# A change to a kernel

A Trainium2 kernel in raw Bass. Each change is traced through the code before it is run; then its result is given, and at the end why.

## The inputs

From the reference program:

~~~python
kernel_name = 'mk_flamingo_gated_d1_seqx_r4_f5d297'
~~~

The reference program's inputs, by name, type and shape:

~~~text
x: float32 [4, 512, 512]
ctx_512: float32 [4, 512, 128]
g_xattn: float32 [1]
g_ffn: float32 [1]
L0_xattn_W: float32 [1, 256]
L0_xattn_b: float32 [1]
L0_ffn_w1: float32 [1408, 512]
L0_ffn_w2: float32 [1408, 512]
L0_ffn_w3: float32 [512, 1408]
~~~

## The kernel

This version passes the check below. Parts that the changes do not touch are left out, as marked.

~~~python
import math
from contextlib import ExitStack
import concourse.bass as bass
from concourse import mybir
ALU = mybir.AluOpType
ACT = mybir.ActivationFunctionType
F32 = mybir.dt.float32
F16 = mybir.dt.float16
AX_X = mybir.AxisListType.X
P = 128
BANK = 512
LN_EPS = 1e-5
RMS_EPS = 1e-6
QUANT_EPS = 1e-5
QMAX = 127.0
TINY = float(2.0 ** -24)
HUGE = float(2.0 ** 24)
def flamingo_gated_ffn(nc, x, ctx_in, g_xattn, g_ffn, W, b, w1, w2, w3, out):
    B, N, D = x.shape
    DC = ctx_in.shape[2]
    H = w1.shape[0]
    T = B * N // P
    TB = N // P
    KD = D // P
    KH = H // P
    CHUNKS = [(c, min(c + BANK, H)) for c in range(0, H, BANK)]
    WCOUNT = float(H * D)
# ... lines 28 to 32 left out
    sj_rows = nc.dram_tensor("sj_rows", (B, N), F32, kind="Internal").ap()
    w_t = [w1.rearrange("(t p) d -> p t d", p=P), w2.rearrange("(t p) d -> p t d", p=P),
           w3.rearrange("(t p) h -> p t h", p=P)]
    UNITS = [(0, 1), (1, 2), (2, 4), (4, 6), (6, 8), (8, 10), (10, 12), (12, 14), (14, 16)]
    UNIT = [u for u, (lo, hi) in enumerate(UNITS) for _ in range(lo, hi)]
    BY_PE = 2
    XQ = 4
    XT = 8
    GATES = 4
    HS = 4
    HQ = 3
    HT = 4
    OUTS = 3
    BY_DVE = T - 2
    HGROUPS = [(0, 2), (2, 4), (4, 6), (6, 8), (8, 10), (10, 12), (12, 14), (14, 15), (15, 16)]
    SGROUPS = [(0, 1), (1, 2), (2, 4), (4, 8), (8, 12), (12, 16)]
    SGROUP = [n for n, (lo, hi) in enumerate(SGROUPS) for _ in range(lo, hi)]
    MGROUPS = [(0, 4), (4, 8), (8, 12), (12, 16)]
    MGROUP = [n for n, (lo, hi) in enumerate(MGROUPS) for _ in range(lo, hi)]
    HGROUP = [n for n, (lo, hi) in enumerate(HGROUPS) for _ in range(lo, hi)]
    AFFINE_ACT = [3, 4, 6]
    AFFINE_DVE = [7]
    W3_FACTOR = 1.0 / QMAX * HUGE
    PIECES = [[(0, 3), (3, 6), (6, 9), (9, 11)], [(0, 3), (3, 6), (6, 9), (9, 11)],
              [(0, 1), (1, 2), (2, 3), (3, 4)]]
    ABS_ACT = [[(0, 0, 3), (1, 5, 6), (2, 6, 8), (3, 10, 11)], [(1, 3, 6), (2, 6, 9), (3, 9, 11)], [(0, 0, 1), (1, 1, 2), (3, 3, 4)]]
    ABS_DVE = [[(1, 3, 5), (2, 8, 9), (3, 9, 10)], [(0, 0, 3)], [(2, 2, 3)]]
    NABS = 8
    GROUPS = [(j, min(j + 2, KH)) for j in range(0, KH, 2)]
    NG = len(GROUPS)
    CONV_DVE = [[], [0, 5], []]
    CONV_ACT = [[], [1], []]
    CONV_POOL = [[], [2, 3, 4], [0, 1, 2, 3]]
    ROWS_ACT = [0, 4, 5, 8, 9]
    ROWS_DVE = [1, 2, 3, 6, 7, 10]
    DIRECT = [0]
    PRODUCTS = 2
    LATE = [n for n in range(B) if n >= PRODUCTS]
    HALF = D // 2
    OUT_DVE = [[], [0, 5]]
    OUT_ACT = [[], [1, 2, 3, 4]]
    def affines(units, n):
        return len([i for i in range(n) if UNIT[i] in units])
    def count(lists, w, last):
        return sum(len(lists[i]) for i in range(w)) + len([g for g in lists[w] if g <= last])
    es = ExitStack()
    with es:
        def sb(name, shape, dt=F32):
            return es.enter_context(nc.sbuf_tensor(name, shape, dt))
        def sem(name):
            return es.enter_context(nc.semaphore(name))
        ident16 = sb("ident16", [P, P], F16)
# ... lines 85 to 102 left out
        xqT = sb("xqT", [P, XT, KD, P], F16)
# ... lines 104 to 108 left out
        raw = [raw_room[:, :].rearrange("p (t d) -> p t d", d=D), raw2[:, 0:KH * D].rearrange("p (t d) -> p t d", d=D),
               raw3[:, :].rearrange("p (t h) -> p t h", h=H)]
        w1T = sb("w1T", [P, KD, H], F16)
        w2T = sb("w2T", [P, KD, H], F16)
        w3T = sb("w3T", [P, KD, KH, P], F16)
        wT = [w1T, w2T]
        hq = sb("hq", [P, HQ, H], F16)
        hqT = sb("hqT", [P, HT, KH, P], F16)
        w3q = sb("w3q", [P, KD, H], F16)
        w2q = hqT[:, :, :, :].rearrange("p s k c -> p (s k c)").rearrange("p (t d) -> p t d", d=D)
# ... lines 119 to 154 left out
        w_step = sb("w_step", [P, 3])
        w_deq = sb("w_deq", [P, 2, 1])
        w_scale = sb("w_scale", [P, 3])
        w3_deq = sb("w3_deq", [P, 1])
        ps = es.enter_context(nc.psum_tensor("ps", [P, 8 * BANK], F32))
        ps_gate = ps[:, 0:3 * BANK]
        ps_up = ps[:, 3 * BANK:6 * BANK]
        ps_y = [ps[:, 6 * BANK:7 * BANK], ps[:, 7 * BANK:8 * BANK]]
        ps_w16 = [ps[:, (3 + i) * BANK:(4 + i) * BANK].bitcast(F16) for i in range(3)]
        ps_rows = [ps[:, i * BANK:(i + 1) * BANK] for i in range(6)]
        ps_last = [ps_y[(T - 1) % 2][:, 0:HALF], ps[:, 0:HALF]]
        ps_x16 = ps_y[0].bitcast(F16)[:, BANK:2 * BANK]
        SUMS = 8
        SCORES = SUMS + 3 * NABS
        X_FLOOR = QUANT_EPS * math.sqrt(RMS_EPS * LN_EPS)
        H_FLOOR = QUANT_EPS * math.sqrt(RMS_EPS)
        X_SQUARE = math.sqrt((1.0 + RMS_EPS) / D)
        X_EPS = math.sqrt(RMS_EPS * LN_EPS) / X_SQUARE
        H_SQUARE = math.sqrt(1.0 / H)
        H_EPS = math.sqrt(RMS_EPS) / H_SQUARE
# ... lines 175 to 202 left out
        w_factored = sem("w_factored")
        w_q_pool = sem("w_q_pool")
        w_q_dve = sem("w_q_dve")
        w_q_act = sem("w_q_act")
        rows_ps = sem("rows_ps")
        rows_act = sem("rows_act")
        rows_dve = sem("rows_dve")
        w1_clip = sem("w1_clip")
        wT_ps = sem("wT_ps")
        wT_act = sem("wT_act")
        wT_dve = sem("wT_dve")
        w3_clip = sem("w3_clip")
        w3_in = [sem(f"w3_in{r}") for r in range(KD)]
        bn_done = sem("bn_done")
# ... lines 217 to 252 left out
        block = es.enter_context(nc.Block())
        def rows_by(rows, n):
            return len([t for t in rows if t < n])
        def transposed_w(w, n):
            lo, hi = GROUPS[n]
            bank = ps_w16[(w * NG + n) % 3]
            return (wT[w][:, :, lo * P:hi * P],
                    bank[:, 0:(hi - lo) * KD * P].rearrange("p (k c) -> p k c", k=KD))
        @block.sync
        def _(sp):
            def load_x(i):
                sp.dma_start(c_all[:, i, 0:D], x_t[i]).then_inc(x_in[i], 16)
            def load_w(w, k):
                lo, hi = PIECES[w][k]
                sp.dma_start(raw[w][:, lo:hi, :], w_t[w][:, lo:hi, :]).then_inc(w_in[w][k], 16)
            def load_ctx(n):
                if n == B - 1:
                    sp.wait_ge(w_q_pool, count(CONV_POOL, 2, 0))
                sp.dma_start(ctx_sb[n], ctx_t[n]).then_inc(ctx_ld[n], 16)
            def load_w_wide():
                sp.dma_start(w_wide[:, :, :].rearrange("p u d -> p (u d)"), W.broadcast_to([P, 2 * DC])).then_inc(w_wide_in, 16)
            def store_sj(n):
                sp.wait_ge(scores_sb, n + 1)
                sp.dma_start(sj_rows[n].rearrange("(p t) -> p t", p=P),
                             s_half[:, n, 1, :]).then_inc(sj_stored[n - PRODUCTS], 16)
            def spread_sj(n):
                sp.wait_ge(sj_stored[n - PRODUCTS], 16)
                sp.dma_start(sj_wide[:, n - len(DIRECT), :],
                             sj_rows[n:n + 1].broadcast_to([P, N])).then_inc(sj_in[n - PRODUCTS], 16)
            def turn_w3(r):
                sp.wait_ge(w3_clip, r + 1)
                sp.dma_start_transpose(w3T[:, r, :, :], w3q[:, r, :]).then_inc(w3_in[r], 16)
            def turn_x(i):
                sp.wait_ge(xq_done, i + 1)
                if i >= XT:
                    sp.wait_ge(up_ps, i - XT + 1)
                sp.dma_start_transpose(xqT[:, i % XT, :, :], xq[:, i % XQ, :]).then_inc(xT_in[i % XQ], 16)
            def turn_h(t):
                if t == T - 1:
                    sp.wait_ge(hq_last, 1)
                else:
                    sp.wait_ge(hq_done, t + 1)
                if t == 0:
                    sp.wait_ge(wT_ps, NG)
                if t == 2:
                    sp.wait_ge(s_summed, len(LATE))
                if t >= HT:
                    sp.wait_ge(y_ps, t - HT + 1)
                sp.dma_start_transpose(hqT[:, t % HT, :, :], hq[:, t % HQ, :]).then_inc(hT_in[t % HQ], 16)
            def store(t):
                sp.wait_ge(out_done[t % OUTS], t // OUTS + 1)
                sp.dma_start(out_t[t], out_ring[:, t % OUTS, :]).then_inc(out_st[t % OUTS], 16)
            def store_half(n):
                t = T - 1
                c = slice(n * HALF, (n + 1) * HALF)
                sp.wait_ge(out_done[t % OUTS], t // OUTS + 1 + n)
                sp.dma_start(out_t[t][:, c], out_ring[:, t % OUTS, c]).then_inc(out_st[t % OUTS], 16)
            load_ctx(0)
            load_x(0)
# ... lines 312 to 320 left out
            load_w(1, 3)
            load_x(2)
            load_x(3)
            load_w(2, 0)
            load_w(2, 1)
            load_w(2, 2)
            load_w(2, 3)
            load_x(4)
            load_x(5)
            load_w_wide()
            load_ctx(2)
            load_x(6)
# ... lines 333 to 397 left out
            for s in range(OUTS):
                sp.wait_ge(out_st[s], 16 * (len(range(s, T, OUTS)) + ((T - 1) % OUTS == s)))
        @block.gpsimd
        def _(pool):
            g = nc.gpsimd
            chain = [0]
            def link(ins):
                chain[0] += 1
                ins.then_inc(smalls_p, 1)
                pool.wait_ge(smalls_p, chain[0])
# ... lines 408 to 415 left out
            g.memset(c_all[:, :, D + 1:D + 2], X_EPS).then_inc(consts, 1)
            link(g.memset(minus_half[:, :], -0.5))
            def hidden_floors():
                pool.wait_ge(wT_ps, NG)
                g.memset(hid[:, :, H:H + 1], H_FLOOR)
                g.memset(hid[:, :, H + 1:H + 2], H_EPS).then_inc(floors, 1)
            def slopes_x(n):
                lo, hi = SGROUPS[n]
                c = slice(lo, hi)
                pool.wait_ge(stats1, hi)
                link(g.tensor_scalar(ln1_ve[:, c], ln1[:, c, 1], LN_EPS, None, ALU.add))
                link(g.tensor_tensor(ln1_r[:, c], ln1_ve[:, c], minus_half[:, 0:hi - lo], ALU.pow))
                if n == 0:
                    pool.wait_ge(t_ready, 1)
                link(g.tensor_scalar(slope[:, c], ln1_r[:, c], t04[:, 0:1], 1.0, ALU.mult, ALU.add))
                g.tensor_tensor(slope_mean[:, c], slope[:, c], ln1[:, c, 0], ALU.mult).then_inc(slopes, 1)
            def mean_x(n):
                lo, hi = MGROUPS[n]
                c = slice(lo, hi)
                pool.wait_ge(stats1, hi)
                pool.wait_ge(th_negs, n + 1)
                g.tensor_tensor(x1_mean[:, c], ln1[:, c, 0], th_neg[:, c], ALU.subtract).then_inc(x_means, 1)
            def affine_x(i):
                pool.wait_ge(icepts, UNIT[i] + 1)
                g.tensor_scalar(c_all[:, i, 0:D], c_all[:, i, 0:D], slope[:, i:i + 1], icept[:, i:i + 1], ALU.mult,
                                ALU.add).then_inc(affine_pool, 1)
            def step_x(u):
                lo, hi = UNITS[u]
                c = slice(lo, hi)
                pool.wait_ge(x_sq_done, hi)
                pool.wait_ge(x_topped, u + 1)
                link(g.tensor_tensor(rnorm[:, c], x1_sq[:, c], minus_half[:, 0:hi - lo], ALU.pow))
                g.tensor_tensor(x_step[:, 0, c], x_top[:, c], rnorm[:, c], ALU.mult).then_inc(x_stepped, 1)
            def dequant_gate(u):
                lo, hi = UNITS[u]
                pool.wait_ge(w_factored, 1)
                pool.wait_ge(x_stepped, u + 1)
                g.tensor_scalar(deq[:, 0, lo:hi], x_step[:, 0, lo:hi], w_deq[:, 0, :], None, ALU.mult).then_inc(dequants, 1)
            def dequant_up(u):
                lo, hi = UNITS[u]
                pool.wait_ge(w_factored, 2)
                pool.wait_ge(x_stepped, u + 1)
                g.tensor_scalar(deq[:, 1, lo:hi], x_step[:, 0, lo:hi], w_deq[:, 1, :], None,
                                ALU.mult).then_inc(dequant_up_0, 1)
            def dequant_x(u):
                lo, hi = UNITS[u]
                pool.wait_ge(w_factored, 2)
                pool.wait_ge(x_stepped, u + 1)
                g.tensor_tensor(deq[:, :, lo:hi], x_step[:, :, lo:hi].broadcast_to([P, 2, hi - lo]),
                                w_deq[:, :, :].broadcast_to([P, 2, hi - lo]), ALU.mult).then_inc(dequants, 1)
            def quant_x(i):
                pool.wait_ge(x_scaled, UNIT[i] + 1)
                if BY_PE <= i - XQ:
                    pool.wait_ge(xT_in[i % XQ], 16 * ((i - XQ - BY_PE) // XQ + 1))
                elif i >= XQ:
                    pool.wait_ge(xT_ps, i - XQ + 1)
                g.tensor_scalar(xq[:, i % XQ, :], c_all[:, i, 0:D], x_scale[:, i:i + 1], QMAX * TINY, ALU.mult,
                                ALU.mult).then_inc(xq_done, 1)
            def add_mean(i):
                pool.wait_ge(xq_done, i + 1)
                pool.wait_ge(x_sq_done, i + 1)
                pool.wait_ge(x_topped, UNIT[i] + 1)
                pool.wait_ge(x_means, MGROUP[i] + 1)
                g.tensor_scalar(c_all[:, i, 0:D], c_all[:, i, 0:D], x1_mean[:, i:i + 1], 1.0, ALU.add,
                                ALU.mult).then_inc(x1_done, 1)
            def conv_w(w, n):
                pool.wait_ge(w_scaled, w + 1)
                if w < 2:
                    lo, hi = GROUPS[n]
                    g.tensor_scalar(w2q[:, lo:hi, :], raw[w][:, lo:hi, :], w_scale[:, w:w + 1], TINY, ALU.mult,
                                    ALU.min).then_inc(w_q_pool, 1)
                else:
                    g.tensor_scalar(w3q[:, n, :], raw[2][:, n, :], w_scale[:, 2:3], 1.0, ALU.mult,
                                    ALU.mult).then_inc(w_q_pool, 1)
            def ctx_product(n):
                if n == PRODUCTS:
                    pool.wait_ge(w_wide_in, 16)
                    pool.wait_ge(wT_ps, NG)
                else:
                    pool.wait_ge(s_summed, n - PRODUCTS)
                pool.wait_ge(ctx_ld[n], 16)
                g.tensor_tensor(ctx_w[:, :, :, :], ctx_sb[n].rearrange("p (u t) d -> p u t d", u=1).broadcast_to([P, 2, TB, DC]),
                                w_wide[:, :, :].rearrange("p u (t d) -> p u t d", t=1).broadcast_to([P, 2, TB, DC]),
                                ALU.mult).then_inc(ctx_times_w, 1)
            def quant_h(t):
                pool.wait_ge(h_scaled, t + 1)
                if t == 0:
                    pool.wait_ge(ct_ps, PRODUCTS)
                if t >= HQ:
                    pool.wait_ge(hT_in[t % HQ], 16 * (t // HQ))
                g.tensor_scalar(hq[:, t % HQ, :], hid[:, t % HS, 0:H], h_scale[:, t:t + 1], QMAX * TINY, ALU.mult,
                                ALU.mult).then_inc(hq_done, 1)
            def dequant_h(n):
                lo, hi = HGROUPS[n]
                c = slice(lo, hi)
                pool.wait_ge(h_sq_done, hi)
                pool.wait_ge(h_topped, hi)
                if n == 0:
                    pool.wait_ge(w_factored, 3)
                link(g.tensor_tensor(h_r[:, c], h_sq[:, c], minus_half[:, 0:hi - lo], ALU.pow))
                link(g.tensor_tensor(h_step[:, c], h_top[:, c], h_r[:, c], ALU.mult))
                g.tensor_scalar(h_deq[:, c], h_step[:, c], w3_deq[:, 0:1], None, ALU.mult).then_inc(h_deq_done, 1)
            def add_x(t):
                pool.wait_ge(y_out, t + 1)
                o = out_ring[:, t % OUTS, :]
                g.tensor_tensor(o, o, c_all[:, t, 0:D], ALU.add).then_inc(out_done[t % OUTS], 1)
# ... lines 522 to 620 left out
        def _(act):
            s = nc.scalar
            def sum_w(w, k):
                piece, lo, hi = ABS_ACT[w][k]
                n = sum(len(a) for a in ABS_ACT[:w]) + k
                if n >= 2:
                    act.wait_ge(w_abs_act, n - 1)
                act.wait_ge(w_in[w][piece], 16)
                v = raw[w][:, lo:hi, :]
                j = junk[:, n % 2, 0:(hi - lo) * v.shape[2]].rearrange("p (t d) -> p t d", t=hi - lo)
                s.activation(j, v, ACT.Abs, accum_out=w_abs[:, w, k:k + 1]).then_inc(w_abs_act, 1)
            def evac_w(w, n):
                act.wait_ge(wT_ps, n + 1)
                dst, src = transposed_w(w, n)
                s.activation(dst, src, ACT.Sign).then_inc(wT_act, 1)
            def evac_rows(t):
                act.wait_ge(w_scaled, 1)
                act.wait_ge(rows_ps, t + 1)
                s.activation(w1T[:, :, t * P:(t + 1) * P], ps_rows[t % 6].rearrange("p (k c) -> p k c", k=KD), ACT.Copy,
                             scale=w_scale[:, 0:1]).then_inc(rows_act, 1)
            def conv_w(w, n):
                act.wait_ge(w_scaled, w + 1)
                lo, hi = GROUPS[n]
                s.activation(w2q[:, lo:hi, :], raw[w][:, lo:hi, :], ACT.Copy, scale=w_scale[:, w:w + 1]).then_inc(w_q_act, 1)
            def ctx_out(n):
                act.wait_ge(ct_ps, n + 1)
                s.activation(ctxT[:, n % OUTS, :], ps_y[1], ACT.Copy).then_inc(ct_sb[n], 1)
            def th_neg_x(n):
                lo, hi = MGROUPS[n]
                if n == 0:
                    act.wait_ge(t_ready, 1)
                act.wait_ge(tanh_done, hi)
                s.activation(th_neg[:, lo:hi], th_sum[:, lo:hi], ACT.Identity, bias=t03_all[:, 0:1],
                             scale=t03_neg[:, 0:1]).then_inc(th_negs, 1)
            def affine_x(i):
                act.wait_ge(slopes, SGROUP[i] + 1)
                act.wait_ge(icepts, UNIT[i] + 1)
                s.activation(c_all[:, i, 0:D], c_all[:, i, 0:D], ACT.Identity, bias=icept[:, i:i + 1],
                             scale=slope[:, i:i + 1]).then_inc(affine_act, 1)
            def scores_out(n):
                act.wait_ge(sj_ps, n + 1)
                s.activation(sj_wide[:, n - len(DIRECT), :].rearrange("p (c k) -> p c k", k=TB),
                             ps_y[1].rearrange("p (k c) -> p c k", k=TB), ACT.Copy).then_inc(sj_sb, 1)
            def score(i):
                if i >= 4:
                    act.wait_ge(made, UNIT[i - 4] + 1)
                n = i // TB
                act.wait_ge(scores_sb, n + 1)
                if n in DIRECT:
                    act.wait_ge(sj_ps, n + 1)
                    s.activation(th_ring[:, i % 4, :].rearrange("p (c k) -> p c k", k=TB),
                                 ps_y[1].rearrange("p (k c) -> p c k", k=TB), ACT.Tanh, bias=s_half[:, n, 0, i % TB:i % TB + 1],
                                 accum_out=th_sum[:, i:i + 1]).then_inc(tanh_done, 1)
                else:
                    if n in LATE:
                        act.wait_ge(sj_in[n - PRODUCTS], 16)
                    else:
                        act.wait_ge(sj_sb, n + 1 - len(DIRECT))
                    s.activation(th_ring[:, i % 4, :], sj_wide[:, n - len(DIRECT), :], ACT.Tanh, bias=s_half[:, n, 0, i % TB:i % TB + 1],
                                 accum_out=th_sum[:, i:i + 1]).then_inc(tanh_done, 1)
            def square_x(i):
                act.wait_ge(made, UNIT[i] + 1)
                if i >= 2:
                    act.wait_ge(x_sq_done, i - 1)
                if i == 0:
                    act.wait_ge(consts, 4)
                s.activation(junk_x[:, i % 2, :], c_all[:, i, 0:D + 2], ACT.Square, scale=X_SQUARE,
                             accum_out=x1_sq[:, i:i + 1]).then_inc(x_sq_done, 1)
            def evac_x(i):
                act.wait_ge(xT_ps, i + 1)
                s.activation(xqT[:, i % XT, :, :], ps_x16[:, 0:D].rearrange("p (k c) -> p k c", k=KD),
                             ACT.Copy).then_inc(xT_sb, 1)
            def silu(t):
                act.wait_ge(dequants, UNIT[t] + 1)
                if t >= GATES:
                    act.wait_ge(h_done, t - GATES + 1)
                act.wait_ge(gate_ps, t + 1)
                s.activation(gate[:, t % GATES, :], ps_gate[:, 0:H], ACT.Silu,
                             scale=deq[:, 0, t:t + 1]).then_inc(silu_done, 1)
            def square_h(t):
                act.wait_ge(h_done, t + 1)
                if t >= 2:
                    act.wait_ge(h_sq_done, t - 1)
                else:
                    act.wait_ge(w_abs_act, sum(len(a) for a in ABS_ACT))
                if t == 0:
                    act.wait_ge(floors, 1)
                s.activation(junk[:, t % 2, 0:H + 2], hid[:, t % HS, 0:H + 2], ACT.Square, scale=H_SQUARE,
                             accum_out=h_sq[:, t:t + 1]).then_inc(h_sq_done, 1)
            def finish(t):
                act.wait_ge(h_deq_done, HGROUP[t] + 1)
                act.wait_ge(x_means, MGROUP[t] + 1)
                if t >= OUTS:
                    act.wait_ge(out_st[t % OUTS], 16 * (t // OUTS))
                elif t == 2:
                    act.wait_ge(s_summed, 1)
                act.wait_ge(y_ps, t + 1)
                s.activation(out_ring[:, t % OUTS, :], ps_y[t % 2], ACT.Identity, bias=x1_mean[:, t:t + 1],
                             scale=h_deq[:, t:t + 1]).then_inc(y_out, 1)
            for lo, src in [(0, W), (2 * DC, g_xattn.rearrange("(o a) -> o a", o=1)),
                            (2 * DC + 1, g_ffn.rearrange("(o a) -> o a", o=1)),
                            (2 * DC + 2, b.rearrange("(o a) -> o a", o=1))]:
                act.dma_start(row[0:1, lo:lo + src.shape[1]], src).then_inc(row_in, 16)
            act.wait_ge(consts, 1)
            s.activation(junk_x[:, 1, 0:1], ones[:, 0:1], ACT.Silu).then_inc(gates_th, 1)
            def gates():
                act.wait_ge(spread_sb, 1)
                act.wait_ge(gates_th, 1)
                s.activation(t_cols[:, :], g_cols, ACT.Tanh).then_inc(gates_th, 1)
# ... lines 730 to 748 left out
            scores_out(1)
            evac_rows(8)
            evac_rows(9)
            sum_w(2, 0)
            evac_x(1)
            sum_w(2, 1)
            square_x(1)
            conv_w(1, 1)
            evac_w(1, 1)
            sum_w(2, 2)
            evac_w(1, 2)
            evac_w(1, 3)
            evac_w(1, 4)
            th_neg_x(0)
            silu(0)
            score(4)
            score(5)
            square_x(2)
            silu(1)
# ... lines 768 to 844 left out
        def _(dve):
            v = nc.vector
            chain = [0]
            def link(ins):
                chain[0] += 1
                ins.then_inc(smalls_v, 1)
                dve.wait_ge(smalls_v, chain[0])
            def spread_out():
                dve.wait_ge(spread_ps, 1)
                v.tensor_scalar(b_quarter[:, :], ps_y[0][:, 2:3], 0.25, None, ALU.mult)
                v.tensor_copy(spread[:, :], ps_y[0][:, 0:5]).then_inc(spread_sb, 1)
            def gate_factors():
                dve.wait_ge(gates_th, 2)
                v.tensor_scalar(t03[:, :], t_cols[:, 0:1], 0.3, None, ALU.mult)
                v.tensor_scalar(t03_neg[:, :], t_cols[:, 0:1], -0.3 / N, None, ALU.mult)
                v.tensor_scalar(t03_all[:, :], t_cols[:, 0:1], -0.3, None, ALU.mult)
                v.tensor_scalar(t04[:, :], t_cols[:, 0:1], 0.4, None, ALU.mult).then_inc(t_ready, 1)
            def ctx_out(n):
                dve.wait_ge(ct_ps, n + 1)
                v.tensor_copy(ctxT[:, n % OUTS, :], ps_y[1]).then_inc(ct_sb[n], 1)
            def half_scores(n):
                dve.wait_ge(spread_sb, 1)
                dve.wait_ge(scores_ps, n + 1)
                at = SCORES + 2 * TB * n
                v.tensor_scalar(s_half[:, n, :, :],
                                ps_y[0][:, at:at + 2 * TB].rearrange("p (t u) -> p u t", u=2), 0.5, b_quarter[:, 0:1],
                                ALU.mult, ALU.add).then_inc(scores_sb, 1)
            def sum_scores(n):
                dve.wait_ge(ctx_times_w, n - PRODUCTS + 1)
                v.tensor_reduce(out=s_sums[:, n, :, :], in_=ctx_w[:, :, :, :], axis=AX_X, op=ALU.add).then_inc(s_summed, 1)
                dve.wait_ge(s_summed, n - PRODUCTS + 1)
                v.tensor_scalar(s_half[:, n, :, :], s_sums[:, n, :, :], 0.5, b_quarter[:, 0:1], ALU.mult, ALU.add).then_inc(scores_sb, 1)
            def stats_x(u):
                lo, hi = UNITS[u]
                for i in range(lo, hi):
                    dve.wait_ge(x_in[i], 16)
                    v.bn_stats(bn[:, i, :], c_all[:, i, 0:D]).then_inc(bn_done, 1)
                for i in range(lo, hi):
                    dve.wait_ge(bn_done, i + 1)
                    v.bn_aggr(ln1[:, i, :], bn[:, i, :]).then_inc(stats1, 1)
            def intercept(u):
                lo, hi = UNITS[u]
                if u == 0:
                    dve.wait_ge(t_ready, 1)
                dve.wait_ge(tanh_done, hi)
                dve.wait_ge(slopes, SGROUP[hi - 1] + 1)
                for i in range(lo, hi):
                    ins = v.tensor_scalar(icept[:, i:i + 1], th_sum[:, i:i + 1], t03_neg[:, 0:1], slope_mean[:, i:i + 1],
                                          ALU.mult, ALU.subtract)
                ins.then_inc(icepts, 1)
            def affine_x(i):
                dve.wait_ge(slopes, SGROUP[i] + 1)
                dve.wait_ge(icepts, UNIT[i] + 1)
                v.tensor_scalar(c_all[:, i, 0:D], c_all[:, i, 0:D], slope[:, i:i + 1], icept[:, i:i + 1], ALU.mult,
                                ALU.add).then_inc(affine_dve, 1)
            def make_x(u):
                lo, hi = UNITS[u]
                if UNIT[lo] in AFFINE_ACT:
                    dve.wait_ge(affine_act, affines(AFFINE_ACT, hi))
                elif UNIT[lo] in AFFINE_DVE:
                    dve.wait_ge(affine_dve, affines(AFFINE_DVE, hi))
                else:
                    dve.wait_ge(affine_pool, hi - affines(AFFINE_ACT + AFFINE_DVE, hi))
                v.scalar_tensor_tensor(out=c_all[:, lo:hi, 0:D], in0=th_ring[:, lo % 4:lo % 4 + hi - lo, :],
                                       scalar=t03[:, 0:1], in1=c_all[:, lo:hi, 0:D], op0=ALU.mult,
                                       op1=ALU.add).then_inc(made, 1)
            def max_x(u):
                lo, hi = UNITS[u]
                if u == 0:
                    dve.wait_ge(consts, 4)
                dve.wait_ge(made, u + 1)
                v.tensor_reduce(out=x_top[:, lo:hi], in_=c_all[:, lo:hi, 0:D + 1], axis=AX_X, op=ALU.max,
                                apply_absolute_value=True).then_inc(x_topped, 1)
                dve.wait_ge(x_topped, u + 1)
                v.reciprocal(x_scale[:, lo:hi], x_top[:, lo:hi]).then_inc(x_scaled, 1)
            def sum_w(w, k):
                piece, lo, hi = ABS_DVE[w][k]
                dve.wait_ge(w_in[w][piece], 16)
                rows = raw[w][:, lo:hi, :].rearrange("p t d -> p (t d)")
                at = len(ABS_ACT[w]) + k
                v.tensor_reduce(out=w_abs[:, w, at:at + 1], in_=rows, axis=AX_X, op=ALU.add,
                                apply_absolute_value=True).then_inc(w_abs_dve, 1)
            def scale_w(w):
                c = slice(w, w + 1)
                n = len(ABS_ACT[w]) + len(ABS_DVE[w])
                dve.wait_ge(w_sum_ps, w + 1)
                v.reduce_sum(w_tot[:, c], ps_y[0][:, SUMS + w * NABS:SUMS + w * NABS + n], AX_X).then_inc(w_summed, 1)
                dve.wait_ge(w_summed, w + 1)
                link(v.tensor_scalar(w_step[:, c], w_tot[:, c], HUGE / WCOUNT, HUGE * QUANT_EPS, ALU.mult, ALU.max))
                v.reciprocal(w_scale[:, c], w_step[:, c]).then_inc(w_scaled, 1)
            def weight_factor(w):
                dve.wait_ge(w_scaled, w + 1)
                if w == 2:
                    v.tensor_scalar(w3_deq[:, 0:1], w_step[:, 2:3], t_cols[:, 1:2], W3_FACTOR, ALU.mult,
                                    ALU.mult).then_inc(w_factored, 1)
                else:
                    v.tensor_scalar(w_deq[:, w, :], w_step[:, w:w + 1], (HUGE if w == 0 else 1.0) / QMAX, None, ALU.mult).then_inc(w_factored, 1)
            def conv_w(w, n):
                dve.wait_ge(w_scaled, w + 1)
                if w < 2:
                    lo, hi = GROUPS[n]
                    dst, src = w2q[:, lo:hi, :], raw[w][:, lo:hi, :]
                else:
                    dst, src = w3q[:, n, :], raw[2][:, n, :]
                v.tensor_scalar(dst, src, w_scale[:, w:w + 1], TINY, ALU.mult, ALU.min).then_inc(w_q_dve, 1)
            def evac_w(w, n):
                dve.wait_ge(wT_ps, n + 1)
                dst, src = transposed_w(w, n)
                v.tensor_scalar(dst, src, -TINY, HUGE, ALU.max, ALU.mult).then_inc(wT_dve, 1)
            def evac_rows(t):
                dve.wait_ge(w_scaled, 1)
                dve.wait_ge(rows_ps, t + 1)
                v.tensor_scalar(w1T[:, :, t * P:(t + 1) * P], ps_rows[t % 6].rearrange("p (k c) -> p k c", k=KD),
                                w_scale[:, 0:1], TINY, ALU.mult, ALU.min).then_inc(rows_dve, 1)
            def clip_w1(c):
                lo, hi = CHUNKS[c]
                if rows_by(ROWS_ACT, hi // P):
                    dve.wait_ge(rows_act, rows_by(ROWS_ACT, hi // P))
                if rows_by(ROWS_DVE, hi // P):
                    dve.wait_ge(rows_dve, rows_by(ROWS_DVE, hi // P))
                v.tensor_scalar(w1T[:, :, lo:hi], w1T[:, :, lo:hi], TINY, -TINY, ALU.min, ALU.max).then_inc(w1_clip, 1)
            def clip_w3(r):
                if r in CONV_DVE[2]:
                    dve.wait_ge(w_q_dve, count(CONV_DVE, 2, r))
                else:
                    dve.wait_ge(w_q_pool, count(CONV_POOL, 2, r))
                v.tensor_scalar(w3q[:, r, :], w3q[:, r, :], TINY, -TINY, ALU.min, ALU.max).then_inc(w3_clip, 1)
            def hidden(t):
                if UNIT[t] == 0:
                    dve.wait_ge(dequant_up_0, 1)
                else:
                    dve.wait_ge(dequants, UNIT[t] + 1)
                if t >= HS:
                    dve.wait_ge(hq_done, t - HS + 1)
                    dve.wait_ge(h_sq_done, t - HS + 1)
                dve.wait_ge(silu_done, t + 1)
                dve.wait_ge(up_ps, t + 1)
                v.scalar_tensor_tensor(out=hid[:, t % HS, 0:H], in0=ps_up[:, 0:H], scalar=deq[:, 1, t:t + 1],
                                       in1=gate[:, t % GATES, :], op0=ALU.mult, op1=ALU.mult).then_inc(h_done, 1)
            def max_h(t):
                if t == 0:
                    dve.wait_ge(floors, 1)
                dve.wait_ge(h_done, t + 1)
                v.tensor_reduce(out=h_top[:, t:t + 1], in_=hid[:, t % HS, 0:H + 1], axis=AX_X, op=ALU.max,
                                apply_absolute_value=True).then_inc(h_topped, 1)
                dve.wait_ge(h_topped, t + 1)
                v.reciprocal(h_scale[:, t:t + 1], h_top[:, t:t + 1]).then_inc(h_scaled, 1)
            def add_x(t):
                dve.wait_ge(y_out, t + 1)
                o = out_ring[:, t % OUTS, :]
                v.tensor_tensor(o, o, c_all[:, t, 0:D], ALU.add).then_inc(out_done[t % OUTS], 1)
            def quant_last():
                t = T - 1
                dve.wait_ge(h_scaled, t + 1)
                dve.wait_ge(hT_in[t % HQ], 16 * (t // HQ))
                v.tensor_scalar(hq[:, t % HQ, :], hid[:, t % HS, 0:H], h_scale[:, t:t + 1], QMAX * TINY, ALU.mult,
                                ALU.mult).then_inc(hq_last, 1)
            def finish(t):
                dve.wait_ge(out_st[t % OUTS], 16 * (t // OUTS))
                dve.wait_ge(h_deq_done, HGROUP[t] + 1)
                dve.wait_ge(x1_done, t - BY_DVE + 1)
                dve.wait_ge(y_ps, t + 1)
                v.scalar_tensor_tensor(out=out_ring[:, t % OUTS, :], in0=ps_y[t % 2], scalar=h_deq[:, t:t + 1],
                                       in1=c_all[:, t, 0:D], op0=ALU.mult, op1=ALU.add).then_inc(out_done[t % OUTS], 1)
            def finish_half(n):
                t = T - 1
                c = slice(n * HALF, (n + 1) * HALF)
                dve.wait_ge(out_st[t % OUTS], 16 * (t // OUTS))
                dve.wait_ge(h_deq_done, HGROUP[t] + 1)
                dve.wait_ge(x1_done, t - BY_DVE + 1)
                dve.wait_ge(y_ps, t + 1 + n)
                v.scalar_tensor_tensor(out=out_ring[:, t % OUTS, c], in0=ps_last[n], scalar=h_deq[:, t:t + 1],
                                       in1=c_all[:, t, c], op0=ALU.mult, op1=ALU.add).then_inc(out_done[t % OUTS], 1)
# ... lines 1018 to 1045 left out
            evac_rows(10)
            clip_w1(1)
            clip_w1(2)
            sum_w(2, 0)
            evac_w(1, 0)
            conv_w(1, 5)
            stats_x(3)
            scale_w(2)
            weight_factor(1)
            evac_w(1, 5)
            weight_factor(2)
            make_x(2)
            max_x(2)
# ... lines 1059 to 1131 left out
        def _(pe):
            m = nc.tensor
            def spread_row():
                pe.wait_ge(row_in, 64)
                m.matmul(ps_y[0][:, 0:3], ones[0:1, :], row[0:1, 2 * DC:2 * DC + 3], start=True, stop=True)
                m.matmul(ps_y[0][:, 3:4], row[0:1, 0:DC], ones[0:1, 0:1], start=True, stop=True)
                m.matmul(ps_y[0][:, 4:5], row[0:1, DC:2 * DC], ones[0:1, 0:1], start=True, stop=True).then_inc(spread_ps, 1)
            def spare_left(by, n):
                pe.wait_ge({"spread": spread_sb, "scores": scores_sb, "sums": w_summed, "x": xT_sb}[by], n)
            def turn_ctx(n):
                pe.wait_ge(ctx_ld[n], 16)
                if n == 1:
                    pe.wait_ge(tanh_done, TB)
                for k in range(TB):
                    last = m.transpose(ps_y[1][:, k * P:(k + 1) * P], ctx_sb[n][:, k, :], ident32[:, :])
                last.then_inc(ct_ps, 1)
            def scores(n, by, last_n):
                pe.wait_ge(spread_sb, 1)
                spare_left(by, last_n)
                pe.wait_ge(ct_sb[n], 1)
                for k in range(TB):
                    at = SCORES + 2 * (n * TB + k)
                    last = m.matmul(ps_y[0][:, at:at + 2], ctxT[:, n % OUTS, k * P:(k + 1) * P], w_cols, start=True, stop=True)
                last.then_inc(scores_ps, 1)
            def spread_scores(n):
                pe.wait_ge(scores_sb, n + 1)
                for k in range(TB):
                    last = m.transpose(ps_y[1][:, k * P:(k + 1) * P], s_half[:, n, 1, k:k + 1].broadcast_to([P, P]),
                                       ident32[:, :])
                last.then_inc(sj_ps, 1)
            def turn_x(i, by, last_n):
                pe.wait_ge(xq_done, i + 1)
                spare_left(by, last_n)
                for k in range(KD):
                    last = m.transpose(ps_x16[:, k * P:(k + 1) * P], xq[:, i % XQ, k * P:(k + 1) * P], ident16[:, :])
                last.then_inc(xT_ps, 1)
            def sum_w(w, by, last_n):
                spare_left(by, last_n)
                pe.wait_ge(w_abs_act, sum(len(a) for a in ABS_ACT[:w + 1]))
                pe.wait_ge(w_abs_dve, sum(len(a) for a in ABS_DVE[:w + 1]))
                n = len(ABS_ACT[w]) + len(ABS_DVE[w])
                m.matmul(ps_y[0][:, SUMS + w * NABS:SUMS + w * NABS + n], ones[:, :], w_abs[:, w, 0:n], start=True,
                         stop=True).then_inc(w_sum_ps, 1)
            def w_left(w, n):
                if count(OUT_ACT, w, n):
                    pe.wait_ge(wT_act, count(OUT_ACT, w, n))
                if count(OUT_DVE, w, n):
                    pe.wait_ge(wT_dve, count(OUT_DVE, w, n))
            def rows_left(t):
                if rows_by(ROWS_ACT, t + 1):
                    pe.wait_ge(rows_act, rows_by(ROWS_ACT, t + 1))
                if rows_by(ROWS_DVE, t + 1):
                    pe.wait_ge(rows_dve, rows_by(ROWS_DVE, t + 1))
            def turn_rows(t):
                for piece, (lo, hi) in enumerate(PIECES[0]):
                    if lo <= t < hi:
                        pe.wait_ge(w_in[0][piece], 16)
                if t >= 6:
                    rows_left(t - 6)
                for k in range(KD):
                    last = m.transpose(ps_rows[t % 6][:, k * P:(k + 1) * P], raw[0][:, t, k * P:(k + 1) * P], ident32[:, :])
                last.then_inc(rows_ps, 1)
            def turn_w(w, n):
                lo, hi = GROUPS[n]
                k = w * NG + n
                if n < 3:
                    rows_left([9, 10, 5][n])
                else:
                    w_left(w, n - 3)
                if n in CONV_DVE[w]:
                    pe.wait_ge(w_q_dve, count(CONV_DVE, w, n))
                elif n in CONV_ACT[w]:
                    pe.wait_ge(w_q_act, count(CONV_ACT, w, n))
                else:
                    pe.wait_ge(w_q_pool, count(CONV_POOL, w, n))
                at = 0
                for d in range(KD):
                    for t in range(lo, hi):
                        last = m.transpose(ps_w16[k % 3][:, at:at + P], w2q[:, t, d * P:(d + 1) * P], ident16[:, :])
                        at += P
                last.then_inc(wT_ps, 1)
            def product(i, w, bank, done):
                if i >= BY_PE:
                    pe.wait_ge(xT_in[i % XQ], 16 * ((i - BY_PE) // XQ + 1))
                else:
                    pe.wait_ge(xT_sb, i + 1)
                for c, (lo, hi) in enumerate(CHUNKS):
                    if i == 0:
                        if w == 0:
                            rows_left(6 + c)
                            pe.wait_ge(w1_clip, c + 1)
                        else:
                            w_left(w, NG - 1)
                    for k in range(KD):
                        last = m.matmul(bank[:, lo:hi], xqT[:, i % XT, k, :], wT[w][:, k, lo:hi], start=(k == 0),
                                        stop=(k == KD - 1))
                last.then_inc(done, 1)
            def gate_product(t):
                if t >= 1:
                    pe.wait_ge(silu_done, t)
                product(t, 0, ps_gate, gate_ps)
            def up_product(t):
                if t == 0:
                    w_left(1, NG - 1)
                else:
                    pe.wait_ge(h_done, t)
                product(t, 1, ps_up, up_ps)
            def last_product(t):
                if t == 0:
                    pe.wait_ge(w_scaled, 3)
                    for r in range(KD):
                        pe.wait_ge(w3_in[r], 16)
                    pe.wait_ge(scores_sb, PRODUCTS)
                    pe.wait_ge(xT_sb, BY_PE)
                elif t == 1:
                    pe.wait_ge(sj_sb, PRODUCTS - len(DIRECT))
                else:
                    pe.wait_ge(y_out, t - 1)
                pe.wait_ge(hT_in[t % HQ], 16 * (t // HQ + 1))
                if t == T - 1:
                    pe.wait_ge(silu_done, T)
                    for n in range(2):
                        for k in range(KH):
                            last = m.matmul(ps_last[n], hqT[:, t % HT, k, :],
                                            w3T[:, n * KD // 2:(n + 1) * KD // 2, k, :], start=(k == 0), stop=(k == KH - 1))
                        last.then_inc(y_ps, 1)
                    return
                for k in range(KH):
                    last = m.matmul(ps_y[t % 2], hqT[:, t % HT, k, :], w3T[:, :, k, :], start=(k == 0), stop=(k == KH - 1))
                last.then_inc(y_ps, 1)
            pe.wait_ge(consts, 3)
            turn_ctx(0)
# ... lines 1264 to 1281 left out
            sum_w(1, "x", 1)
            turn_rows(10)
            turn_x(1, "sums", 2)
            turn_w(1, 0)
            turn_w(1, 1)
            gate_product(0)
            turn_w(1, 2)
            turn_w(1, 3)
            sum_w(2, "x", 2)
            turn_w(1, 4)
            turn_w(1, 5)
            up_product(0)
            gate_product(1)
            up_product(1)
            gate_product(2)
            up_product(2)
            gate_product(3)
# ... lines 1299 to 1339 left out
_INS = ['x', 'ctx_512', 'g_xattn', 'g_ffn', 'L0_xattn_W', 'L0_xattn_b', 'L0_ffn_w1', 'L0_ffn_w2', 'L0_ffn_w3']
_OUTS = [((4, 512, 512), 'float32')]
def kernel(**inputs):
# ... lines 1343 to 1348 left out
    for name in _INS:
        a = _np.ascontiguousarray(inputs[name])
        arrays[f"in_{name}_dram"] = a
        args.append(nc.dram_tensor(f"in_{name}_dram", a.shape, _mybir.dt.from_np(a.dtype), kind="ExternalInput").ap())
    for i, (shape, dtype) in enumerate(_OUTS):
        dt = _mybir.dt.from_np(_np.dtype(dtype))
        args.append(nc.dram_tensor(f"out_{i}_dram", shape, dt, kind="ExternalOutput").ap())
# ... lines 1356 to 1359 left out
~~~

## The check

Each version is built for the chip and then run in the instruction-level simulator with its race detector on. The run must end, and the outputs must be finite and agree with the reference within bounds. A version can fail by a data race, a semaphore race, a deadlock, NaN or inf, wrong values, a read of memory that it has not written, or a refusal by the build. The simulator fills memory that was never written with NaN and refuses most reads of bytes that still belong to an earlier tile. The race detector takes semaphore waits and drains, with what follows from them, as order. Queue order serves between TensorE's matmuls and transposes, except in the row-tile case below; on another engine it does not order a compute instruction's write after an earlier compute instruction's read, whatever the distance. It also counts as data races, when nothing orders them, two engines on one PSUM bank and 32-partition quadrant, reads included; two matmuls from different row tiles of one tiling mode into one bank and quadrant; and two Pool instructions in which different Q7 cores both read or both write the same 16 partitions, the cores being counted from each operand's start partition. A wait on an engine's compute instruction covers its earlier compute instructions. Most reads of SBUF or PSUM bytes last written under another tensor's name are refused, padding included.

## Change 1, to the kernel above

~~~diff
--- before.py
+++ after.py
@@ -69,8 +69,7 @@
     PRODUCTS = 2
     LATE = [n for n in range(B) if n >= PRODUCTS]
     HALF = D // 2
-    OUT_DVE = [[], [0, 5]]
-    OUT_ACT = [[], [1, 2, 3, 4]]
+    TURNS = [(0, 2), (2, 4), (4, 6)]
     def affines(units, n):
         return len([i for i in range(n) if UNIT[i] in units])
     def count(lists, w, last):
@@ -109,9 +108,8 @@
         raw = [raw_room[:, :].rearrange("p (t d) -> p t d", d=D), raw2[:, 0:KH * D].rearrange("p (t d) -> p t d", d=D),
                raw3[:, :].rearrange("p (t h) -> p t h", h=H)]
         w1T = sb("w1T", [P, KD, H], F16)
-        w2T = sb("w2T", [P, KD, H], F16)
+        w2T = sb("w2T", [P, KH, KD, P], F16)
         w3T = sb("w3T", [P, KD, KH, P], F16)
-        wT = [w1T, w2T]
         hq = sb("hq", [P, HQ, H], F16)
         hqT = sb("hqT", [P, HT, KH, P], F16)
         w3q = sb("w3q", [P, KD, H], F16)
@@ -160,7 +158,6 @@
         ps_gate = ps[:, 0:3 * BANK]
         ps_up = ps[:, 3 * BANK:6 * BANK]
         ps_y = [ps[:, 6 * BANK:7 * BANK], ps[:, 7 * BANK:8 * BANK]]
-        ps_w16 = [ps[:, (3 + i) * BANK:(4 + i) * BANK].bitcast(F16) for i in range(3)]
         ps_rows = [ps[:, i * BANK:(i + 1) * BANK] for i in range(6)]
         ps_last = [ps_y[(T - 1) % 2][:, 0:HALF], ps[:, 0:HALF]]
         ps_x16 = ps_y[0].bitcast(F16)[:, BANK:2 * BANK]
@@ -208,9 +205,8 @@
         rows_act = sem("rows_act")
         rows_dve = sem("rows_dve")
         w1_clip = sem("w1_clip")
-        wT_ps = sem("wT_ps")
-        wT_act = sem("wT_act")
-        wT_dve = sem("wT_dve")
+        w2_clip = sem("w2_clip")
+        w2_in = [sem(f"w2_in{c}") for c in range(3)]
         w3_clip = sem("w3_clip")
         w3_in = [sem(f"w3_in{r}") for r in range(KD)]
         bn_done = sem("bn_done")
@@ -253,11 +249,6 @@
         block = es.enter_context(nc.Block())
         def rows_by(rows, n):
             return len([t for t in rows if t < n])
-        def transposed_w(w, n):
-            lo, hi = GROUPS[n]
-            bank = ps_w16[(w * NG + n) % 3]
-            return (wT[w][:, :, lo * P:hi * P],
-                    bank[:, 0:(hi - lo) * KD * P].rearrange("p (k c) -> p k c", k=KD))
         @block.sync
         def _(sp):
             def load_x(i):
@@ -279,6 +270,11 @@
                 sp.wait_ge(sj_stored[n - PRODUCTS], 16)
                 sp.dma_start(sj_wide[:, n - len(DIRECT), :],
                              sj_rows[n:n + 1].broadcast_to([P, N])).then_inc(sj_in[n - PRODUCTS], 16)
+            def turn_w2(c):
+                sp.wait_ge(w2_clip, TURNS[c][1])
+                lo, hi = CHUNKS[c][0] // P, CHUNKS[c][1] // P
+                sp.dma_start_transpose(w2T[:, lo:hi, :, :].rearrange("p t k c -> p (t k) c"),
+                                       w2q[:, lo:hi, :].rearrange("p t d -> p (t d)")).then_inc(w2_in[c], 16)
             def turn_w3(r):
                 sp.wait_ge(w3_clip, r + 1)
                 sp.dma_start_transpose(w3T[:, r, :, :], w3q[:, r, :]).then_inc(w3_in[r], 16)
@@ -293,7 +289,8 @@
                 else:
                     sp.wait_ge(hq_done, t + 1)
                 if t == 0:
-                    sp.wait_ge(wT_ps, NG)
+                    for c in range(len(CHUNKS)):
+                        sp.wait_ge(w2_in[c], 16)
                 if t == 2:
                     sp.wait_ge(s_summed, len(LATE))
                 if t >= HT:
@@ -321,12 +318,15 @@
             load_w(1, 3)
             load_x(2)
             load_x(3)
+            load_x(4)
+            load_x(5)
+            turn_w2(0)
+            turn_w2(1)
+            turn_w2(2)
             load_w(2, 0)
             load_w(2, 1)
             load_w(2, 2)
             load_w(2, 3)
-            load_x(4)
-            load_x(5)
             load_w_wide()
             load_ctx(2)
             load_x(6)
@@ -416,7 +416,7 @@
             g.memset(c_all[:, :, D + 1:D + 2], X_EPS).then_inc(consts, 1)
             link(g.memset(minus_half[:, :], -0.5))
             def hidden_floors():
-                pool.wait_ge(wT_ps, NG)
+                pool.wait_ge(w2_clip, NG)
                 g.memset(hid[:, :, H:H + 1], H_FLOOR)
                 g.memset(hid[:, :, H + 1:H + 2], H_EPS).then_inc(floors, 1)
             def slopes_x(n):
@@ -490,7 +490,8 @@
             def ctx_product(n):
                 if n == PRODUCTS:
                     pool.wait_ge(w_wide_in, 16)
-                    pool.wait_ge(wT_ps, NG)
+                    for c in range(len(CHUNKS)):
+                        pool.wait_ge(w2_in[c], 16)
                 else:
                     pool.wait_ge(s_summed, n - PRODUCTS)
                 pool.wait_ge(ctx_ld[n], 16)
@@ -629,10 +630,6 @@
                 v = raw[w][:, lo:hi, :]
                 j = junk[:, n % 2, 0:(hi - lo) * v.shape[2]].rearrange("p (t d) -> p t d", t=hi - lo)
                 s.activation(j, v, ACT.Abs, accum_out=w_abs[:, w, k:k + 1]).then_inc(w_abs_act, 1)
-            def evac_w(w, n):
-                act.wait_ge(wT_ps, n + 1)
-                dst, src = transposed_w(w, n)
-                s.activation(dst, src, ACT.Sign).then_inc(wT_act, 1)
             def evac_rows(t):
                 act.wait_ge(w_scaled, 1)
                 act.wait_ge(rows_ps, t + 1)
@@ -754,11 +751,7 @@
             sum_w(2, 1)
             square_x(1)
             conv_w(1, 1)
-            evac_w(1, 1)
             sum_w(2, 2)
-            evac_w(1, 2)
-            evac_w(1, 3)
-            evac_w(1, 4)
             th_neg_x(0)
             silu(0)
             score(4)
@@ -938,7 +931,7 @@
                     v.tensor_scalar(w3_deq[:, 0:1], w_step[:, 2:3], t_cols[:, 1:2], W3_FACTOR, ALU.mult,
                                     ALU.mult).then_inc(w_factored, 1)
                 else:
-                    v.tensor_scalar(w_deq[:, w, :], w_step[:, w:w + 1], (HUGE if w == 0 else 1.0) / QMAX, None, ALU.mult).then_inc(w_factored, 1)
+                    v.tensor_scalar(w_deq[:, w, :], w_step[:, w:w + 1], HUGE / QMAX, None, ALU.mult).then_inc(w_factored, 1)
             def conv_w(w, n):
                 dve.wait_ge(w_scaled, w + 1)
                 if w < 2:
@@ -947,10 +940,15 @@
                 else:
                     dst, src = w3q[:, n, :], raw[2][:, n, :]
                 v.tensor_scalar(dst, src, w_scale[:, w:w + 1], TINY, ALU.mult, ALU.min).then_inc(w_q_dve, 1)
-            def evac_w(w, n):
-                dve.wait_ge(wT_ps, n + 1)
-                dst, src = transposed_w(w, n)
-                v.tensor_scalar(dst, src, -TINY, HUGE, ALU.max, ALU.mult).then_inc(wT_dve, 1)
+            def clip_w2(n):
+                lo, hi = GROUPS[n]
+                if n in CONV_DVE[1]:
+                    dve.wait_ge(w_q_dve, count(CONV_DVE, 1, n))
+                elif n in CONV_ACT[1]:
+                    dve.wait_ge(w_q_act, count(CONV_ACT, 1, n))
+                else:
+                    dve.wait_ge(w_q_pool, count(CONV_POOL, 1, n))
+                v.tensor_scalar(w2q[:, lo:hi, :], w2q[:, lo:hi, :], TINY, -TINY, ALU.min, ALU.max).then_inc(w2_clip, 1)
             def evac_rows(t):
                 dve.wait_ge(w_scaled, 1)
                 dve.wait_ge(rows_ps, t + 1)
@@ -1047,12 +1045,16 @@
             clip_w1(1)
             clip_w1(2)
             sum_w(2, 0)
-            evac_w(1, 0)
+            clip_w2(0)
+            clip_w2(1)
             conv_w(1, 5)
             stats_x(3)
             scale_w(2)
             weight_factor(1)
-            evac_w(1, 5)
+            clip_w2(2)
+            clip_w2(3)
+            clip_w2(4)
+            clip_w2(5)
             weight_factor(2)
             make_x(2)
             max_x(2)
@@ -1172,11 +1174,6 @@
                 n = len(ABS_ACT[w]) + len(ABS_DVE[w])
                 m.matmul(ps_y[0][:, SUMS + w * NABS:SUMS + w * NABS + n], ones[:, :], w_abs[:, w, 0:n], start=True,
                          stop=True).then_inc(w_sum_ps, 1)
-            def w_left(w, n):
-                if count(OUT_ACT, w, n):
-                    pe.wait_ge(wT_act, count(OUT_ACT, w, n))
-                if count(OUT_DVE, w, n):
-                    pe.wait_ge(wT_dve, count(OUT_DVE, w, n))
             def rows_left(t):
                 if rows_by(ROWS_ACT, t + 1):
                     pe.wait_ge(rows_act, rows_by(ROWS_ACT, t + 1))
@@ -1191,25 +1188,6 @@
                 for k in range(KD):
                     last = m.transpose(ps_rows[t % 6][:, k * P:(k + 1) * P], raw[0][:, t, k * P:(k + 1) * P], ident32[:, :])
                 last.then_inc(rows_ps, 1)
-            def turn_w(w, n):
-                lo, hi = GROUPS[n]
-                k = w * NG + n
-                if n < 3:
-                    rows_left([9, 10, 5][n])
-                else:
-                    w_left(w, n - 3)
-                if n in CONV_DVE[w]:
-                    pe.wait_ge(w_q_dve, count(CONV_DVE, w, n))
-                elif n in CONV_ACT[w]:
-                    pe.wait_ge(w_q_act, count(CONV_ACT, w, n))
-                else:
-                    pe.wait_ge(w_q_pool, count(CONV_POOL, w, n))
-                at = 0
-                for d in range(KD):
-                    for t in range(lo, hi):
-                        last = m.transpose(ps_w16[k % 3][:, at:at + P], w2q[:, t, d * P:(d + 1) * P], ident16[:, :])
-                        at += P
-                last.then_inc(wT_ps, 1)
             def product(i, w, bank, done):
                 if i >= BY_PE:
                     pe.wait_ge(xT_in[i % XQ], 16 * ((i - BY_PE) // XQ + 1))
@@ -1221,9 +1199,11 @@
                             rows_left(6 + c)
                             pe.wait_ge(w1_clip, c + 1)
                         else:
-                            w_left(w, NG - 1)
+                            rows_left([9, 10, 5][c])
+                            pe.wait_ge(w2_in[c], 16)
                     for k in range(KD):
-                        last = m.matmul(bank[:, lo:hi], xqT[:, i % XT, k, :], wT[w][:, k, lo:hi], start=(k == 0),
+                        side = w1T[:, k, lo:hi] if w == 0 else w2T[:, lo // P:hi // P, k, :]
+                        last = m.matmul(bank[:, lo:hi], xqT[:, i % XT, k, :], side, start=(k == 0),
                                         stop=(k == KD - 1))
                 last.then_inc(done, 1)
             def gate_product(t):
@@ -1231,9 +1211,7 @@
                     pe.wait_ge(silu_done, t)
                 product(t, 0, ps_gate, gate_ps)
             def up_product(t):
-                if t == 0:
-                    w_left(1, NG - 1)
-                else:
+                if t >= 1:
                     pe.wait_ge(h_done, t)
                 product(t, 1, ps_up, up_ps)
             def last_product(t):
@@ -1282,14 +1260,8 @@
             sum_w(1, "x", 1)
             turn_rows(10)
             turn_x(1, "sums", 2)
-            turn_w(1, 0)
-            turn_w(1, 1)
             gate_product(0)
-            turn_w(1, 2)
-            turn_w(1, 3)
             sum_w(2, "x", 2)
-            turn_w(1, 4)
-            turn_w(1, 5)
             up_product(0)
             gate_product(1)
             up_product(1)
~~~

### Trace

1. The diff, hunk by hunk.
- Constants: `OUT_DVE`/`OUT_ACT` go; `TURNS = [(0, 2), (2, 4), (4, 6)]` comes.
- `w2T` becomes `[P, KH, KD, P]` F16; the list `wT` goes.
- `ps_w16` (banks 3 to 5) goes.
- Semaphores `wT_ps`, `wT_act`, `wT_dve` give way to `w2_clip`, `w2_in[0..2]`.
- `transposed_w` goes.
- SP gains `turn_w2(c)`: DMA transpose `w2q` to `w2T`, waits `w2_clip`, increments `w2_in[c]`.
- `turn_h(0)` waits on all `w2_in` in place of `wT_ps`.
- SP order: `load_x(4)`, `load_x(5)`, `turn_w2(0..2)` now stand before `load_w(2, 0..3)`.
- Pool: `hidden_floors` waits `w2_clip >= NG`; `ctx_product(PRODUCTS)` waits on `w2_in`.
- ACT: `evac_w` and its four calls go.
- DVE: `w_deq` factor `HUGE / QMAX` for both weights; `evac_w` becomes `clip_w2`, called 0, 1 after `sum_w(2, 0)` and 2 to 5 after `weight_factor(1)`.
- PE: `w_left`, `turn_w` and six calls go; `product` waits `rows_left([9, 10, 5][c])` and `w2_in[c]`, and reads `w2T[:, lo // P:hi // P, k, :]`.

2. Sizes. The output is (4, 512, 512), so D = 512, KD = 4, T = 16. `PIECES[0]` ends at 11, so KH = 11 and H = 1408. CHUNKS = (0,512), (512,1024), (1024,1408). GROUPS = (0,2), (2,4), (4,6), (6,8), (8,10), (10,11), NG = 6. `w2T` holds 11·4·128·2 = 11264 bytes per partition, the same as before.

3. Does `turn_w2(c)` wait for the right clips? Chunk 0 is row tiles 0 to 4, groups 0 and 1, wait `w2_clip >= 2`. Chunk 1 is tiles 4 to 8, groups 2 and 3, wait 4. Chunk 2 is tiles 8 to 11, groups 4 and 5, wait 6. `clip_w2` is called in the order 0 to 5 on one engine, so each count names the intended groups. The counts fit.

4. What stands behind those waits on SP? The new order reads:
`turn_w2(0)`, `turn_w2(1)`, `turn_w2(2)`, `load_w(2, 0)`, `load_w(2, 1)`, `load_w(2, 2)`, `load_w(2, 3)`.
`turn_w2(0)` opens with `sp.wait_ge(w2_clip, TURNS[c][1])`. The Trainium skill, "DMA: Bandwidth & Descriptors", states that DMA engines do not wait on semaphores and that the wait takes place on the issuing sequencer before dispatch. So no `load_w(2, k)` is dispatched until `w2_clip` has reached 2, then 4, then 6. `load_w(2, k)` is the only printed incrementer of `w_in[2][k]`.

5. Who increments `w2_clip`? Only `clip_w2` on DVE. The DVE order reads:
`clip_w1(2)`, `sum_w(2, 0)`, `clip_w2(0)`, `clip_w2(1)`.
`sum_w(2, 0)` takes `piece, lo, hi = ABS_DVE[2][0] = (2, 2, 3)` and runs `dve.wait_ge(w_in[2][2], 16)`. That wait stands in the DVE stream before the first `clip_w2`. The Trainium skill, "PSUM — Partial Sum Buffer", gives the VectorE queue as strict FIFO, so `clip_w2(0)` cannot pass it.

6. Does the chain close into a cycle? With numbers:
- SP stops at `turn_w2(0)`, needing `w2_clip >= 2`; the value is 0.
- `w2_clip` reaches 1 and 2 by `clip_w2(0)` and `clip_w2(1)`, both after `sum_w(2, 0)`.
- `sum_w(2, 0)` needs `w_in[2][2] >= 16`; the value is 0.
- `w_in[2][2]` is raised by `load_w(2, 2)`, five calls after `turn_w2(0)` on SP.

Before the change the `load_w(2, k)` calls followed `load_x(3)` with no wait, since `load_w` has none. Now each side waits on the other. Lines 312 to 320 and 333 to 397 of the SP stream are left out; the cycle rests on the printed lines, where `load_w(2, 0..3)` appear once, after the three transposes. Timing has no part in it: both waits are unconditional.

7. A second cycle of the same kind. `clip_w2(2..5)` follow `scale_w(2)`, which waits `w_sum_ps >= 3`. PE `sum_w(2, "x", 2)` waits `w_abs_act >= 4 + 3 + 3 = 10` and `w_abs_dve >= 3 + 1 + 1 = 5`. These need pieces 0, 1, 3 and 2 of w3, all issued after `turn_w2(1)` with its wait for 4 and `turn_w2(2)` with its wait for 6. ACT stops too: its `sum_w(2, 0)` has `ABS_ACT[2][0] = (0, 0, 1)` and waits `w_in[2][0]`, ahead of `evac_x(1)` and `conv_w(1, 1)`. `clip_w2(1)` waits `w_q_act >= count(CONV_ACT, 1, 1) = 1`, which only that `conv_w(1, 1)` gives. The stall is therefore closed along three paths.

8. Could the build refuse first? `turn_w2` issues from SP, writes SBUF and moves F16. The DMA page already cited requires for a transpose a hardware-generated queue, an SBUF destination, a 2-byte type and a partition count that is a multiple of 16; 128 partitions meet it. Chunk 0 has source [128, 2048] and destination [128, 16, 128]; chunk 2 has [128, 1536] and [128, 12, 128]. Both rearranges merge contiguous dims of a slice on `t`. The matmul's moving operand `w2T[:, 0:4, k, :]` is 4 × 128 = 512 columns into one bank, and `w2T[:, 8:11, k, :]` is 384 columns into `ps_up[:, 1024:1408]`. `clip_w2` is an in-place SBUF `tensor_scalar` on F16. The raw Bass waits are run-time matters. No refusal is visible in these operands.

9. Is a race met before the stall? `load_x(4)` and `load_x(5)` move earlier and write `c_all[:, 4 or 5, 0:D]`, read by `stats_x` behind `x_in[i]`. PE now goes from `turn_x(1, "sums", 2)` to `gate_product(0)`, which writes banks 0 to 2 behind `rows_left(6 + c)` and `w1_clip >= c + 1`. Banks 0, 1, 2 last held rows 6, 7, 8, and `rows_left(6)`, `(7)`, `(8)` cover their evacuation. The removed `turn_w` carried `rows_left([9, 10, 5][n])` for banks 3 to 5; `product` keeps it for the first writer of `ps_up`. Those lines order the banks.

10. The places beyond the stall, briefly. `clip_w2` waits: group 0 `w_q_dve >= 1`, group 5 `>= 2`, groups 2, 3, 4 `w_q_pool >= 1, 2, 3`, each the writer of that slice. `w2q` aliases `hqT`; `turn_h(0)` overwrites it only after all `w2_in` reach 16. The values become ±TINY or 0 in place of ±1 or 0, and the factor `HUGE / QMAX` restores the scale. `hidden_floors` waits for six clips, each of which follows a read of `raw[1]`. None of this is reached.

11. Weighing. The cycle of step 6 is certain on every schedule: SP waits for `w2_clip >= 2`, DVE waits for `w_in[2][2] >= 16`, and each increment lies behind the other wait. Step 7 adds further cycles. Step 8 finds no ground for a refusal, and step 9 finds no unordered access before the stall. The version is forecast to build and then stop with SP at `turn_w2(0)` and DVE at or before `sum_w(2, 0)`: a deadlock.

Verdict before the run: it deadlocks (chance of passing: 1 in 100).

### Result

The version deadlocked.

~~~text
DeadlockException: Deadlock detected!
simulate(): machine quiescent with 20 timeline(s) still parked — deadlock:
  core 0 I-1088: parked on SemWait { wait: SyncWait { sync_type: semaphore, id: 138, ant_name: Some("w_in2_2"), wait_mode: sem_ge_imm, wait_value: Some(16), wait_reg: None }, receive_overhead_ns: 7 }
  core 0 I-1580: parked on SemWait { wait: SyncWait { sync_type: semaphore, id: 196, ant_name: Some("xT_sb"), wait_mode: sem_ge_imm, wait_value: Some(2), wait_reg: None }, receive_overhead_ns: 12 }
  core 0 I-298: parked on SemWait { wait: SyncWait { sync_type: semaphore, id: 191, ant_name: Some("x_sq_done"), wait_mode: sem_ge_imm, wait_value: Some(2), wait_reg: None }, receive_overhead_ns: 8 }
[cut]
~~~

## Trying a fix

Steps 6 and 7 found this fault: I-1088 is parked on `w_in2_2` for 16, which `load_w(2, 2)` raises behind `turn_w2(0)`. The message is cut after three of 20 timelines. The repair must issue the four w3 loads before the first clip wait on SP.

~~~diff
--- before.py
+++ after.py
@@ -321,11 +321,11 @@
             load_x(4)
             load_x(5)
-            turn_w2(0)
-            turn_w2(1)
-            turn_w2(2)
             load_w(2, 0)
             load_w(2, 1)
             load_w(2, 2)
             load_w(2, 3)
+            turn_w2(0)
+            turn_w2(1)
+            turn_w2(2)
             load_w_wide()
             load_ctx(2)
~~~

With the w3 loads ahead of the waits, DVE `sum_w(2, 0)` and the ACT sums can finish, `conv_w(1, 1)` follows, and PE `sum_w(2, "x", 2)` releases `scale_w(2)` and the later clips. `stats_x(3)` needs only inputs 4 and 5, already issued. A hidden fault could remain: a left-out line that needs a load behind `turn_w2(2)`, or storage once ordered by the removed PE transposes. The printed chains close, so a pass is more likely. Chance of passing: 80 in 100.

The patched version passed the check.

The run confirms that the printed order was the fault; the patched version was not run on a chip. The patch cures it and gives up the change's placing of the transposes before the w3 loads; `load_x(4)` and `load_x(5)` stay early. "The repair must issue the four w3 loads before the first clip wait" is too strong: by the printed lines, the w3 sums on ACT, and `sum_w(2, 0)` and `scale_w(2)` on DVE, could instead move behind the conversions and clips of w2. Left-out lines could bear on that order.

## Why change 1 failed

The rule, from the code: no wait may precede, in its own stream, the work that its increment depends on, directly or through another engine. Before the change the w3 loads had no such wait between `load_x(3)` and themselves. A chip would hang too (not run): the Trainium skill, "Debugging Trainium Hangs", names unsatisfiable semaphore waits as a cause of hangs.

The trace in hindsight. The forecast was right, and step 6 decided it, from steps 4 and 5. The counts of step 7 recount. Its further cycles were real, and the patched version removes them too: every one of them needed a w3 load that stood behind a clip wait.

Step 6 rested on no other w3 load in SP's left-out lines. Step 10's remark on `hidden_floors` rested on left-out aliasing. The failing run bears out step 8, since the build accepted the kernel, and step 9 as far as the stall, since it ended in a deadlock and not in a race. `up_product(0)`, the first writer of `ps_up` that step 9 names, stands behind `sum_w(2, "x", 2)`, where PE is parked on `xT_sb` for 2. Only the patched run reached it. The patched version keeps step 10's lines, and its pass closes them for the simulator only.

To carry over. When a semaphore wait is inserted ahead of other work in a stream, as here with a DMA put ahead of loads, follow each incrementer that the wait needs back through its own stream. Check that neither it nor anything before it waits, directly or through another engine, on work that now stands behind the new wait.
